# A change to a kernel

A Trainium2 kernel in raw Bass for eight cores. Each change is traced through the code before it is run; then its result is given, and at the end why.

## The inputs

From the reference program:

~~~python
kernel_name = 'mk_seq_postln_d1_jaxref_1024_f1c22a'
~~~

The reference program's inputs, by name, type and shape, before any split over the cores:

~~~text
L0_attn_src: float32 [2, 8192, 1024]
L0_attn_ln1_g: float32 [1024]
L0_attn_ln1_b: float32 [1024]
L0_attn_ln2_g: float32 [1024]
L0_attn_ln2_b: float32 [1024]
L0_attn_W1: float32 [1024, 4096]
L0_attn_b1: float32 [4096]
L0_attn_W2: float32 [4096, 1024]
L0_attn_b2: float32 [1024]
L0_ffn_Wg: float32 [8, 1024]
L0_ffn_bg: float32 [8]
L0_ffn_w1: float32 [8, 2048, 1024]
L0_ffn_w2: float32 [8, 1024, 1024]
~~~

## The kernel

This version passes the check below. Parts that the changes do not touch are left out, as marked.

~~~python
import numpy as np
import ml_dtypes
import concourse.bass as bass
import concourse.mybir as mybir
from concourse.bass_utils import run_bass_kernel_spmd
F32 = mybir.dt.float32
BF16 = mybir.dt.bfloat16
I32 = mybir.dt.int32
U32 = mybir.dt.uint32
AF = mybir.ActivationFunctionType
ALU = mybir.AluOpType
AX = mybir.AxisListType
NCORES = 8
T = 2048
HALO = 256
TH = T + 2 * HALO
D = 1024
DC = 8
H = 16
S = 8192
DFF = 4096
NHC = DFF // 128
NT = T // 128
NKT = TH // 128
NB = NT // 2
E = 8
MDFF = 2048
LN_EPS = 1e-5
CAP = 640
CT = CAP // 128
CH = CAP // 2
NSLOT = E * CAP
ROW = 1088
BIG = 4096.0
W_CT = 512
W_F = 520
W_S = 528
W_T = 536
PRE = (0, 1, 2, 4, 6)
NOS = 5
SBUF_BASE = 16512
SBUF_END = 229376 - 64
class Ctr:
    def __init__(self, nc, name):
        self.h = nc.alloc_semaphore(name)
        self.n = 0
    def inc(self, instr, k=1):
        instr.then_inc(self.h, k)
        self.n += k
        return (self.h, self.n)
    def now(self):
        return (self.h, self.n)
class Bump:
    def __init__(self, lo, hi):
        self.at, self.hi = lo, hi
    def take(self, nbytes):
        o = (self.at + 31) // 32 * 32
        self.at = o + nbytes
        assert self.at <= self.hi, (self.at, self.hi)
        return o
class Builder:
    def __init__(self):
        nc = self.nc = bass.Bass("TRN2", target_bir_lowering=False)
        assert nc.sbuf_base <= SBUF_BASE, nc.sbuf_base
        self.te, self.ve, self.se, self.sy, self.ge = nc.tensor, nc.vector, nc.scalar, nc.sync, nc.gpsimd
# ... lines 66 to 74 left out
        self.moe_entry()
    def wait(self, eng, *toks):
        for tok in toks:
            if tok is None:
                continue
            h, n = tok
            key = (eng.engine, id(h))
            if self.seen.get(key, 0) >= n:
                continue
            self.seen[key] = n
            eng.wait_ge(h, n)
    def dram(self):
        nc = self.nc
        def ext(name, shape, dt=F32):
            return nc.dram_tensor(name, shape, dt, kind="ExternalInput").ap()
        self.d_srcTB = ext("srcTB", [NKT, 128, DC, 128])
        self.d_srcP = ext("srcP", [TH, D])
        self.d_w1 = ext("w1", [D, DFF])
        self.d_w2 = ext("w2", [DFF, D])
# ... lines 94 to 104 left out
        self.d_out = nc.dram_tensor("out", [T, D], F32, kind="ExternalOutput").ap()
        self.d_y = nc.dram_tensor("y_d", [T, D], F32, kind="Internal").ap()
        self.d_acc = nc.dram_tensor("acc_d", [T, D], F32, kind="Internal").ap()
        self.d_pw1 = nc.dram_tensor("pw1_d", [len(PRE), 128, DC, MDFF], BF16, kind="Internal").ap()
        self.d_pw2 = nc.dram_tensor("pw2_d", [len(PRE), 128, DC, D], BF16, kind="Internal").ap()
        self.d_xg = nc.dram_tensor("xg_d", [NSLOT, ROW // 2], I32, kind="Internal").ap()
    def sbuf(self):
        nc = self.nc
        def at(name, shape, dt, off):
            return nc.alloc_sbuf_tensor_at(name, shape, dt, offset=off).ap()
        cb = Bump(SBUF_BASE, SBUF_BASE + 4352)
        def con(name, shape, dt):
            n = int(np.prod(shape[1:])) * (2 if dt == BF16 else 4)
            return at(name, shape, dt, cb.take(n))
        self.IDENT = con("ident_s", [128, 128], BF16)
# ... lines 120 to 127 left out
        self.VONES = con("vones_s", [128, NKT], BF16)
# ... lines 129 to 142 left out
        self.RD = [con(f"rd{k}_s", [128, 6], F32) for k in range(2)]
# ... lines 144 to 163 left out
        RO = W2O + 65536
        self.W1 = at("w1_s", [128, DC, DFF], BF16, W1O)
        self.W2 = at("w2_s", [128, NHC, D], BF16, W2O)
        nb = Bump(RO, SBUF_END)
# ... lines 168 to 173 left out
        RA = nb.at
        a = Bump(RA, SBUF_END)
        self.SRCB = at("srcb", [128, 7, DC, 128], BF16, a.take(7 * 2048))
        self.VTOK = at("vtok", [128, 7, H, 65], BF16, a.take(7 * 2080))
        self.SF = at("sf", [128, 6, D], F32, a.take(6 * 4096))
        x = Bump(W2O + 49152, W2O + 65536)
        self.ES = at("es", [128, 4, 1280], BF16, x.take(4 * 2560))
        self.TMP = at("tmpa", [128, 2, 384], F32, x.take(2 * 1536))
# ... lines 182 to 220 left out
        self.PS = nc.alloc_psum_tensor("ps", [128, 8, 512], F32).ap()
        self.PSB = self.PS.bitcast(BF16)
    def sems(self):
        nc = self.nc
        self.sT, self.sV, self.sS, self.sP = (Ctr(nc, "s_" + x) for x in "tvsp")
        self.cC = Ctr(nc, "c_const")
        self.cI = Ctr(nc, "c_ident")
        self.cKa, self.cKb = Ctr(nc, "c_ka"), Ctr(nc, "c_kb")
        self.cFa, self.cFb = Ctr(nc, "c_fa"), Ctr(nc, "c_fb")
        self.cB2 = Ctr(nc, "c_b2")
        self.cPW = [Ctr(nc, f"c_pw{k}") for k in range(len(PRE))]
        self.cSF = [Ctr(nc, f"c_sf{k}") for k in range(6)]
        self.cK = [Ctr(nc, f"c_k{k}") for k in range(7)]
        self.cYS = [Ctr(nc, f"c_ys{k}") for k in range(3)]
        self.cW1 = Ctr(nc, "c_w1")
        self.cW2 = Ctr(nc, "c_w2")
# ... lines 237 to 251 left out
    def preload_set(self, name):
        from concourse.hw_specs import get_activation_tables
        names = list(get_activation_tables(self.nc.m.arch).keys())
        self.se.add_instruction(mybir.InstLoadActFuncSet(
            name=self.nc.get_next_instruction_name(), act_func_set_id=names.index(name),
            ins=[], outs=[]))
    def stats(self, k, src):
        ve, sV = self.ve, self.sV
        ve.bn_stats(self.ST[k][:, 0:6], src[:, 0:512])
        self.wait(ve, sV.inc(ve.bn_stats(self.ST[k][:, 6:12], src[:, 512:1024])))
        self.wait(ve, sV.inc(ve.bn_aggr(self.MV[k], self.ST[k])))
        return sV.inc(ve.tensor_scalar_add(self.VE[k], self.MV[k][:, 1:2], LN_EPS))
    def rstd(self, k, v_ve):
        self.wait(self.ge, v_ve)
        return self.sP.inc(self.ge.tensor_tensor(self.RS[k], self.VE[k], self.MH, ALU.pow))
    def load_key(self, kt, *free):
        ge = self.ge
        self.wait(ge, *free)
        self.k_tok[kt] = self.cK[kt % 7].inc(ge.dma_start(out=self.SRCB[:, kt % 7], in_=self.d_srcTB[kt]), 16)
    def load_sf(self, kt, *free):
        sy = self.sy
        self.wait(sy, *free)
        self.sf_tok[kt] = self.cSF[kt % 6].inc(
            sy.dma_start(out=self.SF[:, (kt + 4) % 6], in_=self.d_srcP[128 * kt:128 * kt + 128, :]), 16)
    def build_v(self, kt, *free):
        ge, sl = self.ge, kt % 7
        self.wait(ge, *free)
        self.wait(ge, self.sf_tok[kt], self.v_const)
        ge.tensor_copy(self.VTOK[:, sl, :, 64:65], self.VONES[:, kt:kt + 1].unsqueeze(1).broadcast_to([128, H, 1]))
        self.vt_tok[kt] = self.sP.inc(ge.tensor_copy(
            self.VTOK[:, sl, :, 0:64], self.SF[:, (kt + 4) % 6].rearrange("p (h d) -> p h d", h=H)))
    def load_w(self, i):
        if i < 8:
            r = self.d_w1.rearrange("(c p) n -> p c n", p=128)
            self.w1_tok = self.cW1.inc(self.ge.dma_start(out=self.W1[:, i, :], in_=r[:, i, :]), 16)
        else:
            j = 4 * (i - 8)
            r = self.d_w2.rearrange("(c p) n -> p c n", p=128)
            self.w2_tok = self.cW2.inc(self.ge.dma_start(out=self.W2[:, j:j + 4, :], in_=r[:, j:j + 4, :]), 16)
    def prologue(self):
        te, ve, se, sy, ge = self.te, self.ve, self.se, self.sy, self.ge
        self.k_tok, self.sf_tok, self.vt_tok = {}, {}, {}
        for c, hp in ((self.cKa, 0), (self.cKb, 4)):
            tok = c.inc(ge.dma_start(out=self.SRCB[:, 0:5, hp:hp + 4, :],
                                     in_=self.d_srcTB[0:5, :, hp:hp + 4, :].rearrange("k p c n -> p k c n")), 16)
            if hp == 0:
                self.ka_tok = tok
        for kt in range(5):
            self.k_tok[kt] = self.cKb.now()
        v_ident = self.cI.inc(sy.dma_start(out=self.IDENT, in_=self.d_ident), 16)
        self.cC.inc(sy.dma_start(out=self.VONES, in_=self.d_vones), 16)
        self.v_const = self.cC.inc(sy.dma_start(out=self.TRI, in_=self.d_tri), 16)
        rows = self.d_srcP[0:640, :].rearrange("(k p) n -> p k n", p=128)
        for c, lo in ((self.cFa, 0), (self.cFb, 512)):
            c.inc(sy.dma_start(out=self.SF[:, 4:6, lo:lo + 512], in_=rows[:, 0:2, lo:lo + 512]), 16)
            c.inc(sy.dma_start(out=self.SF[:, 0:3, lo:lo + 512], in_=rows[:, 2:5, lo:lo + 512]), 16)
        for kt in range(5):
            self.sf_tok[kt] = self.cFb.now()
        self.load_sf(5)
        self.wait(ge, self.v_const)
        for kt in range(5):
            ge.tensor_copy(self.VTOK[:, kt, :, 64:65], self.VONES[:, kt:kt + 1].unsqueeze(1).broadcast_to([128, H, 1]))
        for half, c in ((0, self.cFa), (1, self.cFb)):
            self.wait(ge, c.now())
            for kt in range(5):
                tok = self.sP.inc(ge.tensor_copy(
                    self.VTOK[:, kt, 8 * half:8 * half + 8, 0:64],
                    self.SF[:, (kt + 4) % 6, 512 * half:512 * half + 512].rearrange("p (h d) -> p h d", h=8)))
                if half == 0:
                    self.va_tok = tok
                else:
                    self.vt_tok[kt] = tok
            if half == 0:
                self.load_key(5)
        self.load_key(6)
        for kt in (6, 7):
            self.load_sf(kt, self.vt_tok[kt - 6])
        ve.memset(self.ONESF, 1.0)
        ve.memset(self.ONESB, 1.0)
        ve.memset(self.MH, -0.5)
        ve.memzero(self.CZ)
        ve.memset(self.CO, 1.0)
        self.wait(ve, v_ident)
        v_id = self.sV.inc(ve.tensor_copy(self.IDENTF, self.IDENT))
        self.preload_set("exp_and_others")
        self.wait(te, self.ka_tok)
        t = self.sT.inc(te.matmul(self.PS[:, 0, :], self.SRCB[0:64, 2, 0, :], self.SRCB[0:64, 0:4, 0, :],
                                  start=True, stop=True))
        self.wait(ve, t)
        v = self.sV.inc(ve.tensor_reduce(self.MROW, self.PS[:, 0, :], AX.X, ALU.max))
        self.wait(te, v, v_id)
        t = self.sT.inc(te.matmul(self.PS[0:1, 1, 0:128], self.MROW, self.IDENTF, is_transpose=True,
                                  start=True, stop=True))
        self.wait(ve, t)
        v = self.sV.inc(ve.tensor_reduce(self.MROW[0:1, :], self.PS[0:1, 1, 0:128], AX.X, ALU.max))
        self.wait(te, v)
        t = self.sT.inc(te.matmul(self.PS[:, 1, 0:1], self.ONESF, self.MROW[0:1, :], start=True, stop=True))
        self.wait(ve, t)
        self.v_negm = self.sV.inc(ve.tensor_scalar(self.NEGM, self.PS[:, 1, 0:1], -1.0, 24.0, ALU.mult, ALU.add))
    def attention(self):
        te, ve, se, sy, ge = self.te, self.ve, self.se, self.sy, self.ge
        sT, sV, sS = self.sT, self.sV, self.sS
        PS, ES = self.PS, self.ES
        NU = NT * 8
        t_qk, t_pv, s_ex, v_mk, v_ev = {}, {}, {}, {}, {}
        self.wait(se, self.v_negm)
        self.wait(ve, self.v_const)
        self.wait(te, self.v_negm)
        tri = self.TRI.unsqueeze(1).broadcast_to([128, 2, 2, 128])
        def qk(n):
            i, hp = divmod(n, 8)
            b0 = 3 * (n % 2)
            if i > 0 or hp == 4:
                self.wait(te, *(self.k_tok[i + j] for j in range(5)))
            if n >= 2:
                self.wait(te, s_ex[n - 2])
            mm = t_e4 = None
            for j, hf in ((4, 0), (1, 1), (0, 0), (2, 1), (1, 0), (3, 1), (2, 0), (4, 1), (3, 0), (0, 1)):
                col = 896 * hf + 128 * j
                if (j, hf) == (0, 1):
                    self.wait(te, t_e4)
                mm = te.matmul(PS[:, b0 + col // 512, col % 512:col % 512 + 128],
                               self.SRCB[64 * hf:64 * hf + 64, (i + j) % 7, hp, :],
                               self.SRCB[64 * hf:64 * hf + 64, (i + 2) % 7, hp, :],
                               start=True, stop=True)
                if t_e4 is None:
                    t_e4 = sT.inc(mm)
            t_qk[n] = sT.inc(mm)
        def ex(n):
            b0 = 3 * (n % 2)
            self.wait(se, t_qk[n])
            if n >= 4:
                self.wait(se, t_pv[n - 4])
            src = bass.AP(PS.tensor, PS.offset + 512 * b0, [[4096, 128], [896, 2], [1, 640]])
            s_ex[n] = sS.inc(se.activation(ES[:, n % 4, :].rearrange("p (h k) -> p h k", h=2), src, AF.Exp,
                                           bias=self.NEGM))
        def mask(n):
            self.wait(ve, s_ex[n])
            e = bass.AP(ES.tensor, ES.offset + (n % 4) * 1280, [[5120, 128], [640, 2], [512, 2], [1, 128]])
            v_mk[n] = sV.inc(ve.tensor_mul(e, e, tri))
        def group(n):
            i, hp = divmod(n, 8)
            return 3 * i + hp // 3
        def pv(n):
            i, hp = divmod(n, 8)
            g = group(n)
            bank = 6 + g % 2
            if i == 0 and hp == 0:
                self.wait(te, self.va_tok)
            if i > 0 or hp == 4:
                self.wait(te, *(self.vt_tok[i + j] for j in range(5)))
            if hp % 3 == 0 and g >= 2:
                self.wait(te, v_ev[g - 2])
            self.wait(te, v_mk[n])
            mm = None
            for hf in range(2):
                c0 = 65 * (2 * (hp % 3) + hf)
                for j in range(5):
                    mm = te.matmul(PS[:, bank, c0:c0 + 65],
                                   ES[:, n % 4, 640 * hf + 128 * j:640 * hf + 128 * j + 128],
                                   self.VTOK[:, (i + j) % 7, 2 * hp + hf, :],
                                   start=(j == 0), stop=(j == 4))
            t_pv[n] = sT.inc(mm)
        def load_consts():
            for out, in_ in ((self.SUT, self.d_sut), (self.B1T, self.d_b1T), (self.MISC, self.d_misc),
                             (self.WG, self.d_wgT.rearrange("(c p) e -> p c e", p=128)),
                             (self.BG, self.d_bg.broadcast_to([128, E]))):
                self.c2_tok = self.cG1.inc(sy.dma_start(out=out, in_=in_), 16)
            self.cG1.inc(sy.dma_start(out=self.G1, in_=self.d_rows[0:1, :].broadcast_to([128, D])), 16)
            self.g1_tok = self.cG1.inc(sy.dma_start(out=self.B1, in_=self.d_rows[1:2, :].broadcast_to([128, D])), 16)
        def evict(n):
            i, hp = divmod(n, 8)
            if hp not in (2, 5, 7):
                return
            g = group(n)
            bank, k = 6 + g % 2, g % 2
            h0 = 6 * (hp // 3)
            nh = 6 if hp != 7 else 4
            p = PS[:, bank, 0:65 * nh].rearrange("p (h c) -> p h c", c=65)
            self.wait(ve, t_pv[n])
            self.wait(ve, sV.inc(ve.reciprocal(self.RD[k][:, 0:nh], p[:, :, 64])))
            tmp = self.TMP[:, k, 0:64 * nh].rearrange("p (h c) -> p h c", c=64)
            v_ev[g] = sV.inc(ve.tensor_mul(tmp, p[:, :, 0:64],
                                           self.RD[k][:, 0:nh].unsqueeze(2).broadcast_to([128, nh, 64])))
            self.wait(ve, v_ev[g], self.sf_tok[i + 2], self.vt_tok[i + 2])
            y = self.SF[:, i % 6, 64 * h0:64 * (h0 + nh)]
            v = sV.inc(ve.tensor_add(y, y, self.TMP[:, k, 0:64 * nh]))
            if hp == 7:
                self.wait(sy, v)
                self.ys_tok[i] = self.cYS[i % 3].inc(
                    sy.dma_start(out=self.d_y[128 * i:128 * i + 128, :], in_=self.SF[:, i % 6]), 16)
                if i == 0:
                    load_consts()
                if i >= 1 and i + 7 < NKT:
                    self.load_sf(i + 7, self.ys_tok[i - 1])
                if i in (3, 4):
                    self.load_u(i - 3)
# ... lines 449 to 451 left out
        for n in range(NU + 4):
            if n < NU:
                qk(n)
                ex(n)
            if 0 <= n - 1 < NU:
                mask(n - 1)
            if 0 <= n - 2 < NU:
                pv(n - 2)
            if 0 <= n - 4 < NU:
                evict(n - 4)
            if n % 8 == 3 and n < NU:
                i = n // 8
                if i + 5 < NKT:
                    self.build_v(i + 5, t_pv[8 * (i - 1) - 1] if i >= 2 else None)
                if i >= 1 and i + 6 < NKT:
                    self.load_key(i + 6, t_qk[8 * i - 1])
                if i < 12:
                    self.load_w(i)
                elif i >= 14:
# ... lines 471 to 481 left out
            if n == NU:
                self.wait(te, s_ex[NU - 2])
                for t in (0, 1):
                    self.prep_ut(t, self.vt_tok[NKT - 1], bank=2 - t)
        self.t_attn = t_pv[NU - 1]
        self.s_attn = s_ex[NU - 1]
        self.v_attn = sV.now()
    def load_u(self, t, *free):
        sy = self.sy
        self.wait(sy, self.ys_tok[t], *free)
        self.u_tok[t] = self.cU[t % 4].inc(sy.dma_start(out=self.U[t % 4], in_=self.d_y[128 * t:128 * t + 128, :]), 16)
    def load_sb(self, t, *free):
        sy = self.sy
        self.wait(sy, *free)
        self.sbl_tok[t] = self.cSB[t % 2].inc(
            sy.dma_start(out=self.SB[t % 2], in_=self.d_srcP[HALO + 128 * t:HALO + 128 * t + 128, :]), 16)
    def add_sb(self, t):
        ve = self.ve
        self.wait(ve, self.sbl_tok[t], self.g2_tok)
        self.v_sba[t] = self.sV.inc(ve.tensor_add(self.SB[t % 2], self.SB[t % 2], self.B2L))
    def prep_stats(self, t):
        self.wait(self.ve, self.u_tok[t])
        k = t % 2
        self.p_r1[t] = self.rstd(k, self.stats(k, self.U[t % 4]))
    def prep_affine(self, t):
        ve, se, ge, sV = self.ve, self.se, self.ge, self.sV
        k, u = t % 2, self.U[t % 4]
        self.wait(ve, self.g1_tok)
        self.wait(ve, sV.inc(ve.scalar_tensor_tensor(u, u, self.MV[k][:, 0:1], self.G1, ALU.subtract, ALU.mult)))
        self.wait(ve, self.p_r1[t])
        self.v_u[t] = sV.inc(ve.scalar_tensor_tensor(u, u, self.RS[k], self.B1, ALU.mult, ALU.add))
    def prep_cast(self, t):
        se = self.se
        self.wait(se, self.v_u[t], self.t_ut.get(t - 1), self.vt_tok[NKT - 1])
        self.s_ub[t] = self.sS.inc(se.copy(self.UBF1 if t == 1 else self.UBF, self.U[t % 4]))
    def transpose8(self, src, *toks, bank=3):
        te = self.te
        self.wait(te, *toks)
        if bank == 3:
            self.wait(te, self.x_bank3)
        mm = None
        for dc in range(DC):
            mm = te.matmul(self.PSB[:, bank, 128 * dc:128 * dc + 128], src[:, 128 * dc:128 * dc + 128], self.IDENT,
                           is_transpose=True, start=True, stop=True)
        return self.sT.inc(mm)
    def prep_ut(self, t, *free, bank=3):
        se = self.se
        self.t_ut[t] = self.transpose8(self.UBF1 if t == 1 else self.UBF, self.s_ub[t], bank=bank)
        self.wait(se, self.t_ut[t], *free)
        c = 128 * (t % 2)
        self.s_ut[t] = self.sS.inc(
            se.copy(self.UT[:, :, c:c + 128], self.PSB[:, bank, :].rearrange("p (c n) -> p c n", c=DC)))
        if bank == 3:
            self.x_bank3 = self.s_ut[t]
    def post(self, t):
        ve, se, sy, sV = self.ve, self.se, self.sy, self.sV
        k, u = 2 + t % 2, self.U[t % 4]
        b = 4 + 2 * (t % 2)
        self.wait(ve, self.t_f2[t], self.s_ub[t])
        self.v_f2[t] = sV.inc(ve.tensor_add(u, u, self.PS[:, b:b + 2, :].rearrange("p b n -> p (b n)")))
        self.wait(ve, self.v_f2[t])
        p = self.rstd(k, self.stats(k, u))
        self.wait(ve, sV.inc(ve.scalar_tensor_tensor(u, u, self.MV[k][:, 0:1], self.G2, ALU.subtract, ALU.mult)))
        self.wait(ve, p, self.v_sba[t])
        self.v_sb[t] = sV.inc(ve.scalar_tensor_tensor(u, u, self.RS[k], self.SB[t % 2], ALU.mult, ALU.add))
        self.wait(ve, self.v_sb[t])
        p = self.rstd(k, self.stats(k, u))
        self.wait(ve, p)
        self.v_x1[t] = sV.inc(ve.tensor_scalar(u, u, self.MV[k][:, 0:1], self.RS[k], ALU.subtract, ALU.mult))
        self.wait(sy, self.v_x1[t])
        self.ac_tok[t] = self.cAC[t % 4].inc(sy.dma_start(out=self.d_acc[128 * t:128 * t + 128, :], in_=u), 16)
        if t + 2 < NT:
            self.load_sb(t + 2, self.v_sb[t])
    def hi_cast(self, t):
        se = self.se
        self.wait(se, self.v_x1[t], self.sc_tok.get(t - 2), self.xi_tok if t % 2 else None)
        self.s_hi[t] = self.sS.inc(se.copy(self.HI[t % 2][:, 0:D], self.U[t % 4]))
    def low(self, t):
        ve = self.ve
        self.wait(ve, self.s_hi[t], self.t_lo.get(t - 1))
        self.v_lo[t] = self.sV.inc(ve.tensor_sub(self.LO, self.U[t % 4], self.HI[t % 2][:, 0:D]))
    def gate_hi(self, t):
        se = self.se
        tok = self.transpose8(self.HI[t % 2], self.s_hi[t])
        self.wait(se, tok, self.t_glo.get(t - 1))
        self.x_bank3 = self.s_ht[t] = self.sS.inc(
            se.copy(self.HT, self.PSB[:, 3, :].rearrange("p (c n) -> p c n", c=DC)))
    def gate_lo(self, t):
        te, se = self.te, self.se
        self.wait(te, self.s_ht[t], self.v_cum.get(t - 1))
        mm = None
        for dc in range(DC):
            mm = te.matmul(self.PS[:, 2, 0:16], self.HT[:, dc, :], self.WGC[:, dc, :], start=(dc == 0), stop=False)
        t_h = self.sT.inc(mm)
        self.t_lo[t] = tok = self.transpose8(self.LO, self.v_lo[t])
        self.wait(se, tok, t_h)
        self.x_bank3 = self.s_lt[t] = self.sS.inc(
            se.copy(self.HT, self.PSB[:, 3, :].rearrange("p (c n) -> p c n", c=DC)))
    def gate_mm(self, t):
        te, ve, se, sV = self.te, self.ve, self.se, self.sV
        g, PS = self.G, self.PS
        self.wait(te, self.s_lt[t])
        mm = None
        for dc in range(DC):
            mm = te.matmul(PS[:, 2, 0:8], self.HT[:, dc, :], self.WGC[:, dc, 0:8], start=False, stop=(dc == DC - 1))
        self.t_glo[t] = self.sT.inc(mm)
        w = lambda ins: self.wait(ve, sV.inc(ins))
        iota = self.MISC[:, 0:16].rearrange("p (a e) -> p a e", a=2)
        self.wait(ve, self.t_glo[t])
        w(ve.tensor_add(g["l1"], PS[:, 2, 8:16], self.BG))
        w(ve.tensor_add(g["lg"], PS[:, 2, 0:8], g["l1"]))
        w(ve.max(g["srt"], g["lg"]))
        sV.inc(ve.tensor_sub(g["df"], g["srt"][:, 1:2], g["srt"][:, 0:1]))
        v_df = sV.now()
        self.wait(se, v_df)
        s_ex = self.sS.inc(se.activation(g["ex"], g["df"], AF.Exp))
        w(ve.max_index(g["ix"], g["srt"], g["lg"]))
        w(ve.tensor_copy(g["ixf"], g["ix"][:, 0:2]))
        w(ve.tensor_tensor(g["oh"], iota, g["ixf"].unsqueeze(2).broadcast_to([128, 2, E]), ALU.is_equal))
        v_ind = sV.inc(ve.tensor_add(g["ind"], g["oh"][:, 0, :], g["oh"][:, 1, :]))
        sV.inc(ve.tensor_tensor(g["mm"][:, 0:1], g["ixf"][:, 0:1], g["ixf"][:, 1:2], ALU.min))
        w(ve.tensor_tensor(g["mm"][:, 1:2], g["ixf"][:, 0:1], g["ixf"][:, 1:2], ALU.max))
        w(ve.tensor_tensor(g["ohm"], iota, g["mm"].unsqueeze(2).broadcast_to([128, 2, E]), ALU.is_equal))
        hii = self.HII[t % 2]
        hif = hii.bitcast(F32)
        self.wait(ve, self.sc_tok.get(t - 2), self.xi_tok if t % 2 else self.v_hi0)
        sV.inc(ve.tensor_scalar(hii[:, W_F:W_F + 16].rearrange("p (a e) -> p a e", a=2), g["ohm"],
                                self.MISC[:, 32 + t:33 + t], BIG, ALU.mult, ALU.add))
        sV.inc(ve.tensor_scalar(hii[:, W_T:W_T + 1], self.MISC[:, 32 + t:33 + t], BIG, None, ALU.add))
        self.wait(ve, s_ex)
        w(ve.tensor_scalar_add(g["df"], g["ex"], 1.0))
        w(ve.reciprocal(g["w"][:, 0:1], g["df"]))
        w(ve.tensor_mul(g["w"][:, 1:2], g["ex"], g["w"][:, 0:1]))
        w(ve.tensor_mul(g["ow"], g["oh"], g["w"].unsqueeze(2).broadcast_to([128, 2, E])))
        w(ve.tensor_add(self.CTALL[:, t, :], g["ow"][:, 0, :], g["ow"][:, 1, :]))
        sV.inc(ve.tensor_copy(hif[:, W_CT:W_CT + 8], self.CTALL[:, t, :]))
        self.v_ind[t] = v_ind
    def gate_cnt(self, t):
        te, ve, ge, sV = self.te, self.ve, self.ge, self.sV
        g, PS = self.G, self.PS
# ... lines 622 to 628 left out
        w(ve.tensor_add(g["sl"], PS[:, 2, 16:24], self.BASEC))
# ... lines 630 to 638 left out
    def ffn(self):
        te, ve, se, sy, ge = self.te, self.ve, self.se, self.sy, self.ge
        sT, sV, sS = self.sT, self.sV, self.sS
# ... lines 642 to 653 left out
        self.cB2.inc(sy.dma_start(out=self.B2F, in_=self.d_rows[4:5, :].broadcast_to([3, D])), 16)
# ... lines 655 to 668 left out
        lo = self.LO[0:3, :]
        self.wait(ve, self.cB2.now())
        for k in range(3):
            self.wait(ve, sV.inc(ve.tensor_copy(lo, self.B2F)))
# ... lines 673 to 680 left out
        def clear_lists():
            self.wait(se, v_in)
            self.xi_tok = self.cXI.inc(se.dma_start(
                out=self.d_xg.rearrange("(t p) c -> p t c", p=128),
                in_=self.HII[1].unsqueeze(1).broadcast_to([128, NSLOT // 128, ROW // 2])), 16)
# ... lines 686 to 688 left out
        precast = self.precast_list()
        s_h = {}
        for b in range(NB):
# ... lines 692 to 696 left out
            for hc in range(NHC):
# ... lines 698 to 707 left out
                s_h[n] = sS.inc(se.activation(self.HQ[:, hc, :], self.PS[:, bank, 0:256], AF.Relu,
                                              bias=self.B1T[:, hc:hc + 1]))
                self.t_f1end = t1
                if b == 0 and hc == 20:
                    clear_lists()
                if b > 0:
                    if hc == 0:
# ... lines 715 to 734 left out
                    if hc == 28:
                        self.add_sb(ta)
                        self.add_sb(tb)
                    if hc == 4 and precast:
                        precast.pop(0)()
                if more and hc == 15:
                    if b > 0:
                        self.load_u(na, self.ac_tok[pa], self.s_hi[pa], self.v_lo[pa])
                        self.load_u(nb, self.ac_tok[pb], self.s_hi[pb], self.v_lo[pb])
                if more and hc == 22:
                    self.prep_stats(na)
                    self.prep_affine(na)
                if more and hc == 26:
                    self.prep_stats(nb)
                    self.prep_affine(nb)
            self.wait(te, self.w2_tok, v_b2, self.v_attn)
            if not more:
                self.early_expert_loads()
            for k, t in enumerate((ta, tb)):
# ... lines 754 to 761 left out
                for hc in range(NHC):
# ... lines 763 to 770 left out
                    if more and k == 0:
                        if hc == 2:
                            self.prep_cast(na)
                        if hc == 8:
                            self.prep_ut(na, self.t_f1end)
                        if hc == 16:
                            self.prep_cast(nb)
                        if hc == 22:
                            self.prep_ut(nb)
                    if k == 1:
                        if hc == 4 and precast:
                            precast.pop(0)()
                        if hc == 22:
                            self.hi_cast(ta)
                            self.low(ta)
                        if not more and hc == 25:
                            self.gate_hi(ta)
                        if not more and hc == 28:
                            self.gate_lo(ta)
                self.t_f2[t] = sT.inc(mm)
        while precast:
            precast.pop(0)()
        ta, tb = NT - 2, NT - 1
        self.post(tb)
        self.gate_mm(ta)
# ... lines 796 to 803 left out
    def early_expert_loads(self):
        self.e1_tok, self.e2_tok = {}, {}
        self.load_w1e(0, self.t_f1end)
    def precast_list(self):
        ge = self.ge
        def part(x, w, lo, hi):
            def go():
                src, dst = ((self.d_mw1, self.d_pw1), (self.d_mw2, self.d_pw2))[w]
                self.pw_tok[x] = self.cPW[x].inc(ge.dma_start(
                    out=dst[x][:, lo:hi, :],
                    in_=src[PRE[x]].rearrange("(c p) n -> p c n", p=128)[:, lo:hi, :]), 16)
            return go
# ... lines 816 to 820 left out
    def moe_entry(self):
        nc = self.nc
        te, ve, se, sy, ge = self.te, self.ve, self.se, self.sy, self.ge
        sV = self.sV
        g = self.G
        self.preload_set("silu_and_others")
        self.wait(ve, sV.now())
        self.wait(ve, sV.inc(ve.tensor_sub(g["sl"], self.BASEC, self.MISC[:, 24:32])))
        self.wait(ve, sV.inc(ve.tensor_reduce(g["df"], g["sl"], AX.X, ALU.max)))
        v_fl = sV.inc(ve.tensor_scalar(self.FLAG, g["df"], float(CAP), None, ALU.is_gt))
        for eng in (te, ve, se, sy, ge):
            self.wait(eng, v_fl)
        over = nc.values_load(self.FLAG[0:1, 0:1], min_val=0, max_val=1, skip_runtime_bounds_check_because="written as 0 or 1 by is_gt")
        with nc.If(over > 0):
# ... lines 835 to 837 left out
        with nc.Else():
            self.sparse()
    def load_w1e(self, e, *free):
        if e in PRE:
            self.wait(self.sy, self.pw_tok[PRE.index(e)], *free)
            self.e1_tok[e] = self.cE1[e % 2].inc(
                self.sy.dma_start(out=self.W1E[e % 2], in_=self.d_pw1[PRE.index(e)]), 16)
            return []
        def part(c):
            def go():
                self.wait(self.ge, *free)
                self.e1_tok[e] = self.cD1[e % 2].inc(self.ge.dma_start(
                    out=self.W1E[e % 2][:, c:c + 2, :],
                    in_=self.d_mw1[e].rearrange("(c p) n -> p c n", p=128)[:, c:c + 2, :]), 16)
            return go
        return [part(c) for c in (0, 2, 4, 6)]
    def load_w2e(self, e, *free):
        if e in PRE:
            self.wait(self.sy, self.pw_tok[PRE.index(e)], *free)
            self.e2_tok[e] = self.cE2[e % 2].inc(
                self.sy.dma_start(out=self.W2E[e % 2], in_=self.d_pw2[PRE.index(e)]), 16)
            return
        self.wait(self.ge, *free)
        self.e2_tok[e] = self.cD2[e % 2].inc(self.ge.dma_start(
            out=self.W2E[e % 2], in_=self.d_mw2[e].rearrange("(c p) n -> p c n", p=128)), 16)
    def sparse(self):
        te, ve, se, sy, ge = self.te, self.ve, self.se, self.sy, self.ge
        sT, sV, sS, sP = self.sT, self.sV, self.sS, self.sP
        PS, PSB = self.PS, self.PSB
        xg_tok, ga_tok, gs_tok, os_tok = {}, {}, {}, {}
        t_xt, s_xt, t_w1, t_w2, v_y, v_o = {}, {}, {}, {}, {}, {}
        end_b = (self.t_f2end, self.v_cum[NT - 1], self.s_lt[NT - 1], self.sc_tok[NT - 1], self.sc_tok[NT - 2],
                 *(self.ac_tok[t] for t in range(NT - 4, NT)))
        def load_xg(e, *free):
            self.wait(sy, *free)
            xg_tok[e] = self.cXG[e % 2].inc(sy.dma_start(
                out=self.XGI[e % 2],
                in_=self.d_xg[CAP * e:CAP * e + CAP, :].rearrange("(t p) c -> p t c", p=128)), 16)
# ... lines 876 to 998 left out
                    def finish(gi=gi, sl=sl, q=q, p_r=p_r, k=k, t=t, e=e):
                        o = gi % NOS
                        self.wait(ve, p_r, os_tok.get(gi - NOS))
                        v_o[gi] = sV.inc(ve.tensor_scalar(self.OS[o], self.GA[sl], self.MV[q][:, 0:1], self.RS[q],
                                                          ALU.subtract, ALU.mult))
                        self.wait(ge, v_o[gi])
                        os_tok[gi] = self.cOS[o].inc(ge.indirect_dma_start(
                            out=self.d_out, out_offset=bass.IndirectOffsetOnAxis(ap=self.XGI[k][:, t, W_S + e:W_S + e + 1], axis=0),
                            in_=self.OS[o], in_offset=None, bounds_check=self.r_tok, oob_is_err=False), 16)
# ... lines 1008 to 1021 left out
        for c in self.cGS:
            self.wait(ge, c.now())
    def dense(self):
        nc = self.nc
        te, ve, se, sy, ge = self.te, self.ve, self.se, self.sy, self.ge
        fT, fV, fS, fP = (Ctr(nc, "f_" + x) for x in "tvsp")
        fD, fO = Ctr(nc, "f_d"), Ctr(nc, "f_o")
        PS, PSB = self.PS, self.PSB
# ... lines 1030 to 1032 left out
        for eng in (te, ve, se, sy, ge):
            self.wait(eng, *end_b)
        self.wait(ge, *self.e1_tok.values(), *self.e2_tok.values())
        W1E, W2E = self.W1E[0], self.W2E[0]
        o_tok = t_end = v_end = None
        for c in range(4):
            rows = self.d_acc[512 * c:512 * c + 512, :].rearrange("(t p) n -> p t n", p=128)
            self.wait(ge, t_end, v_end, o_tok)
            fD.inc(ge.dma_start(out=self.FX, in_=rows), 16)
            self.wait(ge, fD.now())
            d_x = fD.inc(ge.dma_start(out=self.FY, in_=rows), 16)
            self.wait(te, d_x)
            for t in range(4):
                if t:
                    self.wait(te, fS.now())
                mm = None
                for dc in range(DC):
# ... lines 1050 to 1052 left out
                fS.inc(se.copy(self.FXT[:, :, 128 * t:128 * t + 128],
                               PSB[:, 0, :].rearrange("p (c n) -> p c n", c=DC)))
            self.wait(te, fS.now())
            for e in range(E):
                self.wait(ge, t_end, v_end, d_x)
                fD.inc(ge.dma_start(out=W1E, in_=self.d_mw1[e].rearrange("(c p) n -> p c n", p=128)), 16)
                self.wait(ge, fD.now())
                d_w = fD.inc(ge.dma_start(out=W2E, in_=self.d_mw2[e].rearrange("(c p) n -> p c n", p=128)), 16)
                self.wait(te, d_w, v_end)
                for j in range(DC):
                    if j:
                        self.wait(te, fV.now())
                    mm = None
                    for x in range(2):
# ... lines 1067 to 1071 left out
                    if j:
                        self.wait(se, fV.now())
                    s = fS.inc(se.activation(self.FSG, PS[:, 0, :], AF.Silu))
                    self.wait(ve, s, tt)
                    fV.inc(ve.tensor_mul(self.FA[:, j, :], self.FSG, PS[:, 1, :]))
                self.wait(te, fV.now())
                for t in range(4):
                    if t:
                        self.wait(te, fV.now())
                    mm = None
                    for hf in range(2):
# ... lines 1083 to 1104 left out
_NC_CACHE = {}
def get_nc():
    if "nc" not in _NC_CACHE:
        _NC_CACHE["nc"] = Builder().nc
    return _NC_CACHE["nc"]
def make_inputs(core, X):
    bf = ml_dtypes.bfloat16
    b, t0 = core // 4, 2048 * (core % 4)
    src = np.asarray(X["L0_attn_src"][b], np.float32)
    pad = np.zeros((TH, D), np.float32)
    lo, hi = max(0, t0 - HALO), min(S, t0 + T + HALO)
    pad[lo - (t0 - HALO):hi - (t0 - HALO)] = src[lo:hi]
    srcTB = np.ascontiguousarray(pad.reshape(NKT, 128, DC, 128).transpose(0, 3, 2, 1))
    inside = (np.arange(TH) + t0 - HALO >= 0) & (np.arange(TH) + t0 - HALO < S)
    vones = inside.reshape(NKT, 128).T.astype(np.float32).astype(bf)
    k = np.arange(128)[:, None]
# ... lines 1121 to 1123 left out
    misc[:, 0:16] = np.tile(np.arange(8), 2)[None, :]
    misc[0:3, 16:19] = np.eye(3)
    misc[:, 24:32] = (np.arange(8) * CAP)[None, :]
    misc[:, 32:48] = np.arange(16)[None, :] * 128 + np.arange(128)[:, None] - BIG
    f = lambda n: np.asarray(X[n], np.float32)
    return {
        "srcTB": srcTB,
        "srcP": pad,
        "w1": np.ascontiguousarray(f("L0_attn_W1")),
        "w2": np.ascontiguousarray(f("L0_attn_W2")),
# ... lines 1134 to 1146 left out
def kernel(**inputs):
    nc = get_nc()
    in_maps = [make_inputs(c, inputs) for c in range(NCORES)]
    res = run_bass_kernel_spmd(nc, in_maps, core_ids=list(range(NCORES)))
    out = np.empty((2, S, D), np.float32)
    for c in range(NCORES):
        b, t0 = c // 4, 2048 * (c % 4)
        out[b, t0:t0 + T] = np.asarray(res.results[c]["out"])
    return out
~~~

## The check

Each version is built for the chip and then run in the instruction-level simulator with its race detector on. The run must end, and the outputs must be finite and agree with the reference within bounds. A version can fail by a data race, a semaphore race, a deadlock, NaN or inf, wrong values, a read of memory that it has not written, or a refusal by the build. The simulator fills memory that was never written with NaN and refuses most reads of bytes that still belong to an earlier tile.

## Change 1, to the kernel above

~~~diff
--- before.py
+++ after.py
@@ -36,7 +36,7 @@
 W_F = 520
 W_S = 528
 W_T = 536
-PRE = (0, 1, 2, 4, 6)
+PRE = (0, 1, 3, 5)
 NOS = 5
 SBUF_BASE = 16512
 SBUF_END = 229376 - 64
@@ -87,7 +87,6 @@
         nc = self.nc
         def ext(name, shape, dt=F32):
             return nc.dram_tensor(name, shape, dt, kind="ExternalInput").ap()
-        self.d_srcTB = ext("srcTB", [NKT, 128, DC, 128])
         self.d_srcP = ext("srcP", [TH, D])
         self.d_w1 = ext("w1", [D, DFF])
         self.d_w2 = ext("w2", [DFF, D])
@@ -174,7 +173,7 @@
         RA = nb.at
         a = Bump(RA, SBUF_END)
         self.SRCB = at("srcb", [128, 7, DC, 128], BF16, a.take(7 * 2048))
-        self.VTOK = at("vtok", [128, 7, H, 65], BF16, a.take(7 * 2080))
+        self.VTOK = at("vtok", [128, 7, 8, 130], BF16, a.take(7 * 2080))
         self.SF = at("sf", [128, 6, D], F32, a.take(6 * 4096))
         x = Bump(W2O + 49152, W2O + 65536)
         self.ES = at("es", [128, 4, 1280], BF16, x.take(4 * 2560))
@@ -225,12 +224,10 @@
         self.sT, self.sV, self.sS, self.sP = (Ctr(nc, "s_" + x) for x in "tvsp")
         self.cC = Ctr(nc, "c_const")
         self.cI = Ctr(nc, "c_ident")
-        self.cKa, self.cKb = Ctr(nc, "c_ka"), Ctr(nc, "c_kb")
         self.cFa, self.cFb = Ctr(nc, "c_fa"), Ctr(nc, "c_fb")
         self.cB2 = Ctr(nc, "c_b2")
         self.cPW = [Ctr(nc, f"c_pw{k}") for k in range(len(PRE))]
         self.cSF = [Ctr(nc, f"c_sf{k}") for k in range(6)]
-        self.cK = [Ctr(nc, f"c_k{k}") for k in range(7)]
         self.cYS = [Ctr(nc, f"c_ys{k}") for k in range(3)]
         self.cW1 = Ctr(nc, "c_w1")
         self.cW2 = Ctr(nc, "c_w2")
@@ -264,10 +261,18 @@
     def rstd(self, k, v_ve):
         self.wait(self.ge, v_ve)
         return self.sP.inc(self.ge.tensor_tensor(self.RS[k], self.VE[k], self.MH, ALU.pow))
-    def load_key(self, kt, *free):
-        ge = self.ge
-        self.wait(ge, *free)
-        self.k_tok[kt] = self.cK[kt % 7].inc(ge.dma_start(out=self.SRCB[:, kt % 7], in_=self.d_srcTB[kt]), 16)
+    def key_blocks(self, kt, hp, n, bank, col):
+        mm = None
+        for j in range(n):
+            mm = self.te.matmul(self.PSB[:, bank, col + 128 * j:col + 128 * j + 128],
+                                self.VTOK[:, kt % 7, hp + j, 1:129], self.IDENT,
+                                is_transpose=True, start=True, stop=True)
+        return self.sT.inc(mm)
+    def key_copy(self, eng, ctr, kt, hp, n, bank, col, *toks):
+        self.wait(eng, *toks)
+        dst = self.SRCB[:, kt % 7, hp:hp + n, :]
+        src = self.PSB[:, bank, col:col + 128 * n].rearrange("p (c k) -> p c k", c=n)
+        return ctr.inc(eng.tensor_copy(dst, src) if eng is self.ve else eng.copy(dst, src))
     def load_sf(self, kt, *free):
         sy = self.sy
         self.wait(sy, *free)
@@ -277,9 +282,9 @@
         ge, sl = self.ge, kt % 7
         self.wait(ge, *free)
         self.wait(ge, self.sf_tok[kt], self.v_const)
-        ge.tensor_copy(self.VTOK[:, sl, :, 64:65], self.VONES[:, kt:kt + 1].unsqueeze(1).broadcast_to([128, H, 1]))
+        ge.tensor_copy(self.VTOK[:, sl, :, 0:130:129], self.VONES[:, kt:kt + 1].unsqueeze(1).broadcast_to([128, 8, 2]))
         self.vt_tok[kt] = self.sP.inc(ge.tensor_copy(
-            self.VTOK[:, sl, :, 0:64], self.SF[:, (kt + 4) % 6].rearrange("p (h d) -> p h d", h=H)))
+            self.VTOK[:, sl, :, 1:129], self.SF[:, (kt + 4) % 6].rearrange("p (c n) -> p c n", c=8)))
     def load_w(self, i):
         if i < 8:
             r = self.d_w1.rearrange("(c p) n -> p c n", p=128)
@@ -291,13 +296,6 @@
     def prologue(self):
         te, ve, se, sy, ge = self.te, self.ve, self.se, self.sy, self.ge
         self.k_tok, self.sf_tok, self.vt_tok = {}, {}, {}
-        for c, hp in ((self.cKa, 0), (self.cKb, 4)):
-            tok = c.inc(ge.dma_start(out=self.SRCB[:, 0:5, hp:hp + 4, :],
-                                     in_=self.d_srcTB[0:5, :, hp:hp + 4, :].rearrange("k p c n -> p k c n")), 16)
-            if hp == 0:
-                self.ka_tok = tok
-        for kt in range(5):
-            self.k_tok[kt] = self.cKb.now()
         v_ident = self.cI.inc(sy.dma_start(out=self.IDENT, in_=self.d_ident), 16)
         self.cC.inc(sy.dma_start(out=self.VONES, in_=self.d_vones), 16)
         self.v_const = self.cC.inc(sy.dma_start(out=self.TRI, in_=self.d_tri), 16)
@@ -310,20 +308,17 @@
         self.load_sf(5)
         self.wait(ge, self.v_const)
         for kt in range(5):
-            ge.tensor_copy(self.VTOK[:, kt, :, 64:65], self.VONES[:, kt:kt + 1].unsqueeze(1).broadcast_to([128, H, 1]))
+            ge.tensor_copy(self.VTOK[:, kt, :, 0:130:129], self.VONES[:, kt:kt + 1].unsqueeze(1).broadcast_to([128, 8, 2]))
         for half, c in ((0, self.cFa), (1, self.cFb)):
             self.wait(ge, c.now())
             for kt in range(5):
                 tok = self.sP.inc(ge.tensor_copy(
-                    self.VTOK[:, kt, 8 * half:8 * half + 8, 0:64],
-                    self.SF[:, (kt + 4) % 6, 512 * half:512 * half + 512].rearrange("p (h d) -> p h d", h=8)))
-                if half == 0:
-                    self.va_tok = tok
-                else:
+                    self.VTOK[:, kt, 4 * half:4 * half + 4, 1:129],
+                    self.SF[:, (kt + 4) % 6, 512 * half:512 * half + 512].rearrange("p (c n) -> p c n", c=4)))
+                if half:
                     self.vt_tok[kt] = tok
             if half == 0:
-                self.load_key(5)
-        self.load_key(6)
+                self.va_tok = tok
         for kt in (6, 7):
             self.load_sf(kt, self.vt_tok[kt - 6])
         ve.memset(self.ONESF, 1.0)
@@ -334,7 +329,11 @@
         self.wait(ve, v_ident)
         v_id = self.sV.inc(ve.tensor_copy(self.IDENTF, self.IDENT))
         self.preload_set("exp_and_others")
-        self.wait(te, self.ka_tok)
+        self.wait(te, self.va_tok, v_ident)
+        t_k = [self.key_blocks(kt, 0, 4, kt, 0) for kt in range(5)]
+        self.k_half = [self.key_copy(*((ve, self.sV) if kt % 2 else (se, self.sS)), kt, 0, 4, kt, 0, t_k[kt])
+                       for kt in range(5)]
+        self.wait(te, *self.k_half)
         t = self.sT.inc(te.matmul(self.PS[:, 0, :], self.SRCB[0:64, 2, 0, :], self.SRCB[0:64, 0:4, 0, :],
                                   start=True, stop=True))
         self.wait(ve, t)
@@ -351,9 +350,9 @@
     def attention(self):
         te, ve, se, sy, ge = self.te, self.ve, self.se, self.sy, self.ge
         sT, sV, sS = self.sT, self.sV, self.sS
-        PS, ES = self.PS, self.ES
+        PS, PSB, ES = self.PS, self.PSB, self.ES
         NU = NT * 8
-        t_qk, t_pv, s_ex, v_mk, v_ev = {}, {}, {}, {}, {}
+        t_qk, t_pv, s_ex, v_mk, v_ev, t_kb, v_kc = {}, {}, {}, {}, {}, {}, {}
         self.wait(se, self.v_negm)
         self.wait(ve, self.v_const)
         self.wait(te, self.v_negm)
@@ -364,7 +363,11 @@
             if i > 0 or hp == 4:
                 self.wait(te, *(self.k_tok[i + j] for j in range(5)))
             if n >= 2:
-                self.wait(te, s_ex[n - 2])
+                self.wait(te, s_ex[n - 2], v_kc.get(n - 2))
+            kt = i + 5
+            if kt < NKT and 3 <= hp < 7:
+                self.wait(te, self.vt_tok[kt])
+                t_kb[n] = self.key_blocks(kt, 2 * (hp - 3), 2, b0 + 1, 256)
             mm = t_e4 = None
             for j, hf in ((4, 0), (1, 1), (0, 0), (2, 1), (1, 0), (3, 1), (2, 0), (4, 1), (3, 0), (0, 1)):
                 col = 896 * hf + 128 * j
@@ -385,6 +388,23 @@
             src = bass.AP(PS.tensor, PS.offset + 512 * b0, [[4096, 128], [896, 2], [1, 640]])
             s_ex[n] = sS.inc(se.activation(ES[:, n % 4, :].rearrange("p (h k) -> p h k", h=2), src, AF.Exp,
                                            bias=self.NEGM))
+        def second_halves():
+            self.wait(te, self.vt_tok[4])
+            for kts, bank, eng, ctr in (((0, 1), 7, se, sS), ((2, 3), 6, ve, sV), ((4,), 7, se, sS)):
+                if kts == (4,):
+                    self.wait(te, self.k_tok[0])
+                t = [self.key_blocks(kt, 4, 4, bank, 512 * (kt % 2)) for kt in kts][-1]
+                self.wait(eng, t)
+                dst = self.SRCB[:, kts[0]:kts[0] + len(kts), 4:8, :]
+                src = PSB[:, bank, 0:512 * len(kts)].rearrange("p (k c n) -> p k c n", k=len(kts), c=4)
+                tok = ctr.inc(eng.tensor_copy(dst, src) if eng is ve else eng.copy(dst, src))
+                for kt in kts:
+                    self.k_tok[kt] = tok
+        def key_part(n):
+            if n in t_kb:
+                i, hp = divmod(n, 8)
+                v_kc[n] = self.key_copy(ve, sV, i + 5, 2 * (hp - 3), 2, 3 * (n % 2) + 1, 256, t_kb[n], s_ex[n])
+                self.k_tok[i + 5] = v_kc[n]
         def mask(n):
             self.wait(ve, s_ex[n])
             e = bass.AP(ES.tensor, ES.offset + (n % 4) * 1280, [[5120, 128], [640, 2], [512, 2], [1, 128]])
@@ -402,14 +422,16 @@
                 self.wait(te, *(self.vt_tok[i + j] for j in range(5)))
             if hp % 3 == 0 and g >= 2:
                 self.wait(te, v_ev[g - 2])
+            if i == 0:
+                self.wait(te, self.k_tok[3], self.k_tok[4] if g == 1 else None)
             self.wait(te, v_mk[n])
             mm = None
             for hf in range(2):
-                c0 = 65 * (2 * (hp % 3) + hf)
+                c0 = 130 * (hp % 3) + 65 * hf
                 for j in range(5):
                     mm = te.matmul(PS[:, bank, c0:c0 + 65],
                                    ES[:, n % 4, 640 * hf + 128 * j:640 * hf + 128 * j + 128],
-                                   self.VTOK[:, (i + j) % 7, 2 * hp + hf, :],
+                                   self.VTOK[:, (i + j) % 7, hp, 65 * hf:65 * hf + 65],
                                    start=(j == 0), stop=(j == 4))
             t_pv[n] = sT.inc(mm)
         def load_consts():
@@ -427,12 +449,14 @@
             bank, k = 6 + g % 2, g % 2
             h0 = 6 * (hp // 3)
             nh = 6 if hp != 7 else 4
-            p = PS[:, bank, 0:65 * nh].rearrange("p (h c) -> p h c", c=65)
+            base, pairs = PS.offset + 512 * bank, nh // 2
+            sums = bass.AP(PS.tensor, base, [[4096, 128], [130, pairs], [129, 2]])
+            vals = bass.AP(PS.tensor, base + 1, [[4096, 128], [130, pairs], [64, 2], [1, 64]])
+            rd = self.RD[k][:, 0:nh].rearrange("p (c h) -> p c h", h=2)
             self.wait(ve, t_pv[n])
-            self.wait(ve, sV.inc(ve.reciprocal(self.RD[k][:, 0:nh], p[:, :, 64])))
-            tmp = self.TMP[:, k, 0:64 * nh].rearrange("p (h c) -> p h c", c=64)
-            v_ev[g] = sV.inc(ve.tensor_mul(tmp, p[:, :, 0:64],
-                                           self.RD[k][:, 0:nh].unsqueeze(2).broadcast_to([128, nh, 64])))
+            self.wait(ve, sV.inc(ve.reciprocal(rd, sums)))
+            tmp = self.TMP[:, k, 0:64 * nh].rearrange("p (c h d) -> p c h d", h=2, d=64)
+            v_ev[g] = sV.inc(ve.tensor_mul(tmp, vals, rd.unsqueeze(3).broadcast_to([128, pairs, 2, 64])))
             self.wait(ve, v_ev[g], self.sf_tok[i + 2], self.vt_tok[i + 2])
             y = self.SF[:, i % 6, 64 * h0:64 * (h0 + nh)]
             v = sV.inc(ve.tensor_add(y, y, self.TMP[:, k, 0:64 * nh]))
@@ -453,18 +477,20 @@
             if n < NU:
                 qk(n)
                 ex(n)
+            if n == 1:
+                second_halves()
             if 0 <= n - 1 < NU:
+                key_part(n - 1)
                 mask(n - 1)
             if 0 <= n - 2 < NU:
                 pv(n - 2)
             if 0 <= n - 4 < NU:
                 evict(n - 4)
+            if n % 8 == 0 and n < NU and n // 8 + 5 < NKT:
+                i = n // 8
+                self.build_v(i + 5, t_pv[8 * (i - 1) - 1] if i >= 2 else None)
             if n % 8 == 3 and n < NU:
                 i = n // 8
-                if i + 5 < NKT:
-                    self.build_v(i + 5, t_pv[8 * (i - 1) - 1] if i >= 2 else None)
-                if i >= 1 and i + 6 < NKT:
-                    self.load_key(i + 6, t_qk[8 * i - 1])
                 if i < 12:
                     self.load_w(i)
                 elif i >= 14:
@@ -708,7 +734,7 @@
                 s_h[n] = sS.inc(se.activation(self.HQ[:, hc, :], self.PS[:, bank, 0:256], AF.Relu,
                                               bias=self.B1T[:, hc:hc + 1]))
                 self.t_f1end = t1
-                if b == 0 and hc == 20:
+                if b == 0 and hc == 8:
                     clear_lists()
                 if b > 0:
                     if hc == 0:
@@ -735,18 +761,16 @@
                     if hc == 28:
                         self.add_sb(ta)
                         self.add_sb(tb)
-                    if hc == 4 and precast:
-                        precast.pop(0)()
-                if more and hc == 15:
-                    if b > 0:
+                    if hc == 26:
+                        for go in precast[2 * b - 2:2 * b]:
+                            go()
+                    if more and hc == 2:
                         self.load_u(na, self.ac_tok[pa], self.s_hi[pa], self.v_lo[pa])
+                    if more and hc == 15:
                         self.load_u(nb, self.ac_tok[pb], self.s_hi[pb], self.v_lo[pb])
                 if more and hc == 22:
                     self.prep_stats(na)
                     self.prep_affine(na)
-                if more and hc == 26:
-                    self.prep_stats(nb)
-                    self.prep_affine(nb)
             self.wait(te, self.w2_tok, v_b2, self.v_attn)
             if not more:
                 self.early_expert_loads()
@@ -773,13 +797,13 @@
                             self.prep_cast(na)
                         if hc == 8:
                             self.prep_ut(na, self.t_f1end)
-                        if hc == 16:
+                            self.prep_stats(nb)
+                            self.prep_affine(nb)
+                        if hc == 20:
                             self.prep_cast(nb)
-                        if hc == 22:
+                        if hc == 27:
                             self.prep_ut(nb)
                     if k == 1:
-                        if hc == 4 and precast:
-                            precast.pop(0)()
                         if hc == 22:
                             self.hi_cast(ta)
                             self.low(ta)
@@ -788,8 +812,6 @@
                         if not more and hc == 28:
                             self.gate_lo(ta)
                 self.t_f2[t] = sT.inc(mm)
-        while precast:
-            precast.pop(0)()
         ta, tb = NT - 2, NT - 1
         self.post(tb)
         self.gate_mm(ta)
@@ -1114,7 +1136,6 @@
     pad = np.zeros((TH, D), np.float32)
     lo, hi = max(0, t0 - HALO), min(S, t0 + T + HALO)
     pad[lo - (t0 - HALO):hi - (t0 - HALO)] = src[lo:hi]
-    srcTB = np.ascontiguousarray(pad.reshape(NKT, 128, DC, 128).transpose(0, 3, 2, 1))
     inside = (np.arange(TH) + t0 - HALO >= 0) & (np.arange(TH) + t0 - HALO < S)
     vones = inside.reshape(NKT, 128).T.astype(np.float32).astype(bf)
     k = np.arange(128)[:, None]
@@ -1127,7 +1148,6 @@
     misc[:, 32:48] = np.arange(16)[None, :] * 128 + np.arange(128)[:, None] - BIG
     f = lambda n: np.asarray(X[n], np.float32)
     return {
-        "srcTB": srcTB,
         "srcP": pad,
         "w1": np.ascontiguousarray(f("L0_attn_W1")),
         "w2": np.ascontiguousarray(f("L0_attn_W2")),
~~~

### Trace

1. Hunks in order.
- `PRE` shrinks to (0, 1, 3, 5); `d_pw1`, `d_pw2` and `cPW` follow `len(PRE)`.
- `d_srcTB`, `cKa`, `cKb`, `cK` and `load_key` are removed.
- `VTOK` becomes [128, 7, 8, 130], still 2080 B per slot.
- New `key_blocks` (PE transposes of VTOK into PSB) and `key_copy` (PSB to SRCB).
- `build_v` and the prologue write ones at columns 0 and 129, values at 1:129.
- The prologue transposes keys 0-4, chunks 0:4, into banks 0-4.
- `qk` gains a wait on `v_kc[n-2]` and transposes into bank `b0+1`.
- New `second_halves` (banks 7, 6, 7) and `key_part`.
- `pv` gains `k_tok` waits and new column expressions; `evict` gets new access patterns.
- `build_v` moves to `n % 8 == 0`.
- `ffn`: `clear_lists`, precast, `load_u`, `prep_*` move.
- `make_inputs` drops `srcTB`.
Lines of `precast_list`, `__init__`, `attention` 449-451 and 471-481, and parts of `ffn` are left out.

2. Layout. Chunk c holds [1, head 2c, head 2c+1, 1]. `pv` reads `65*hf:65*hf+65`: hf 0 gives sum then values, hf 1 values then sum. Per pair, the sums sit at 0 and 129, matching `[130, pairs], [129, 2]`. Values sit at 1..64 and 65..128, matching `base + 1, [64, 2], [1, 64]`. Three pairs use 390 of 512 columns. The maths agrees with the old form.

3. Operand legality. `VTOK[..., 1:129]` starts 2 bytes past a word. The Trainium skill, "SBUF — State Buffer", asks only for element-size alignment, and bf16 meets it. The transposes write bf16 runs of 128 starting at even columns, so each pair is an aligned word. `vals` is an fp32 PSUM read with three free dims and is the only PSUM input of `tensor_mul`. `key_copy` runs on VectorE or ScalarE, both of which read PSUM.

4. Prologue. TensorE waits `va_tok` (the last half-0 copy) and `v_ident`; it reads only columns 1:129 of chunks 0:4. Each `key_copy` waits `t_k[kt]` and has its own bank. `self.wait(te, *self.k_half)` precedes the matmul into bank 0 and all later ones. `k_tok` is empty until `second_halves`; its first reader is `pv(0)` at n = 2, and `second_halves` runs at n = 1. No missing key.

5. `second_halves`. `vt_tok[4]` is the last half-1 copy on GpSimd, covering keys 0-4. Bank 7 takes keys 0 and 1 at bf16 columns 0 and 512; ScalarE copies after `t`. Key 4 reuses bank 7 after `self.wait(te, self.k_tok[0])`. `pv(0)` writes bank 6 after `k_tok[3]`, the VectorE copy from bank 6. `pv(3)` (g = 1) writes bank 7 after `k_tok[4]`. `qk(4)` waits all five tokens before reading chunk 4. Both banks are handed over by a wait.

6. Do the key transposes in `qk` overlap the scores? hf 0 covers columns 0..639: bank `b0`, then `b0+1` fp32 0:128. hf 1 covers 896..1535: `b0+1` 384:512, then `b0+2`. The transposes cover bf16 256:512, that is fp32 128:256. `ex` reads `[896, 2], [1, 640]` and skips it. Every score matmul has `start=True, stop=True`, so cleared written-bits harm nothing. The bytes are disjoint.

7. Engines on bank `b0+1`. The Trainium skill, "PSUM — Partial Sum Buffer", forbids two engines on one bank and quadrant at once, even at disjoint columns. `key_part(n)` waits `t_kb[n]` and `s_ex[n]`, so VectorE reads after ScalarE, and `s_ex[n]` follows `t_qk[n]`. `qk(n+2)` waits `s_ex[n]` and `v_kc[n]`. For n = 3, `key_part(3)` is traced at trip 4, before `qk(5)`; for n = 6, at trip 7, before `qk(8)`. `qk(n+1)` uses the other three banks. Engine pairs are ordered.

8. Row tiles in `qk`. The same page warns that two TensorE writes from different row tiles into one bank collide. The scores use 64-row tiles, and the old code guards the one shared case: `(0, 1)` lands at column 896, bank `b0+1`, and waits `t_e4`, the `(4, 0)` write at column 512. The new transposes span all 128 rows and write `b0+1` directly ahead of `(4, 0)`, with no wait. A full-array matmul shares rows 0-63 with `(4, 0)`, so these are not disjoint row tiles of one tiling mode. Matmuls start and complete in program order, and `t_e4` therefore also puts `(0, 1)` after the transposes. Whether the detector treats a 128-row tile followed by a 64-row tile as a conflict, the Trainium skill does not say; this remains a risk, not a finding.

9. SRCB slot reuse. Key i+5 goes to slot (i+5) % 7, earlier held by key i-2, last read by `qk(8(i-2)+7)`. The write waits `t_kb[n]`, a later `sT` value. For i = 0 and 1, slots 5 and 6 are fresh. hp 3..6 write chunks 0:2 up to 6:8. `k_tok[i+5]` ends as `v_kc[8i+6]`, the highest of four `sV` values, and `qk(8i+8)` waits it. For i = 14, kt = 19 is the last key and `qk(120)` reads keys 15..19. `qk` of tile i reads slots i..i+4 only, so the written slot is not in use.

10. `build_v` at n = 8i. It needs `sf_tok[i+5]`: keys 5, 6, 7 come from the prologue, and `load_sf(i'+7)` comes from `evict(8i'+7)` at trip 8i'+11. For i = 3, key 8 is traced at trip 19, before 24; for i = 14, key 19 at trip 107, before 112. The overwritten VTOK slot held key i-2, last read by `pv(8(i-1)-1)`, which is the wait given; its transposes came earlier on `sT`. The SF slot (kt+4) % 6 is next written by `evict`, behind `vt_tok[i+2]`. Deadlock? `build_v(5)` follows the prologue copies on GpSimd; `load_sf(7)` waits `vt_tok[1]`, already issued. `qk(8i+3)` waits `vt_tok[i+5]`, whose load depends on `ys_tok[i-3]`, long before. No cycle.

11. Removed waits. `load_key` carried GpSimd's wait on `t_qk[8i-1]`, which guarded only SRCB; step 9 covers it. `load_w` writes W1 and W2 columns without using it.

12. Precast. b runs 1..7, so `precast[0:14]` executes and the final drain loop is gone. The list length is built in the left-out lines 816-820. At four parts per expert it would be 16, and entries 14 and 15 would never run. The old schedule offered 7 + 8 = 15 slots for five experts, which fits three parts each, giving 12 now. That agrees but is not proved by printed lines. `early_expert_loads` needs `pw_tok[0]`, set in early blocks.

13. `load_u(na)` at hc == 2 now sits under `b > 0`. It reads `ac_tok[pa]`, set by `post(pa)`; `s_hi[pa]` and `v_lo[pa]` come from the previous block at k == 1, hc == 22. The call to `post(pa)` lies under `if hc == 0:` in left-out lines or nearby; its place is not printed. The load carries the same three tokens as before.

14. `prep_stats(nb)` and `prep_affine(nb)` move to k == 0, hc == 8. They use stat slot `t % 2` = 1, while `post` uses 2 and 3. `prep_cast(nb)` waits `v_u[nb]` and `t_ut[na]`. `prep_ut(nb)` waits `x_bank3` on TensorE and `t_ut[nb]` on ScalarE, which is later than `t_f1end`, so UT is free. `clear_lists` keeps its `v_in` wait.

15. Weighing. No printed line gives a certain fault. Possible ones, in order met: a build error from an unset token (step 13), a bank conflict on `b0+1` (step 8), a missing precast part (step 12). The riskiest new access is the VectorE read of bank `b0+1` in `key_part`, closed by `s_ex[n]` before it and by `self.wait(te, s_ex[n - 2], v_kc.get(n - 2))` after it. The version is expected to pass.

Verdict before the run: it passes the check (chance of passing: 62 in 100).

### Result

The version passed the check.

## Why change 1 passed

A near version failed with a data race:

~~~text
PsumBankConflict: PSUM bank conflict (core 0): Activation READ(ps) and the earlier PE WRITE(ps) both use PSUM bank 7, partitions 0-31, and nothing orders them: the earlier instruction is PE instruction #51 and engine Activation is only synchronized with PE instructions through #47.
Prior Instruction I-288 :  PE Matmult out=[dt.bfloat16@ps_set+8064:[[8192, 128], [1, 128]]] in=[dt.bfloat16@ident_s_47_set:[[128, 128], [1, 128]], dt.bfloat16@vtok_107_set+1951:[[7280, 128], [1, 128]]] start_tensor_calc=True stop_tensor_calc=True is_transpose=True tile_size=(128, 128) tile_position=(0, 0)  update:S[s_t]++1
[cut]
~~~

From that version to this one:

~~~diff
--- before.py
+++ after.py
@@ -351,5 +351,5 @@
         te, ve, se, sy, ge = self.te, self.ve, self.se, self.sy, self.ge
         sT, sV, sS = self.sT, self.sV, self.sS
-        PS, ES = self.PS, self.ES
+        PS, PSB, ES = self.PS, self.PSB, self.ES
         NU = NT * 8
         t_qk, t_pv, s_ex, v_mk, v_ev, t_kb, v_kc = {}, {}, {}, {}, {}, {}, {}
@@ -390,12 +390,15 @@
                                            bias=self.NEGM))
         def second_halves():
-            free = None
             self.wait(te, self.vt_tok[4])
-            for kt in range(5):
-                eng, ctr = (ve, sV) if kt % 2 else (se, sS)
-                if kt >= 2:
-                    self.wait(te, self.k_tok[kt - 2])
-                t = self.key_blocks(kt, 4, 4, 7, 512 * (kt % 2))
-                self.k_tok[kt] = self.key_copy(eng, ctr, kt, 4, 4, 7, 512 * (kt % 2), t)
+            for kts, bank, eng, ctr in (((0, 1), 7, se, sS), ((2, 3), 6, ve, sV), ((4,), 7, se, sS)):
+                if kts == (4,):
+                    self.wait(te, self.k_tok[0])
+                t = [self.key_blocks(kt, 4, 4, bank, 512 * (kt % 2)) for kt in kts][-1]
+                self.wait(eng, t)
+                dst = self.SRCB[:, kts[0]:kts[0] + len(kts), 4:8, :]
+                src = PSB[:, bank, 0:512 * len(kts)].rearrange("p (k c n) -> p k c n", k=len(kts), c=4)
+                tok = ctr.inc(eng.tensor_copy(dst, src) if eng is ve else eng.copy(dst, src))
+                for kt in kts:
+                    self.k_tok[kt] = tok
         def key_part(n):
             if n in t_kb:
@@ -420,6 +423,6 @@
             if hp % 3 == 0 and g >= 2:
                 self.wait(te, v_ev[g - 2])
-            if g == 1:
-                self.wait(te, self.k_tok[3], self.k_tok[4])
+            if i == 0:
+                self.wait(te, self.k_tok[3], self.k_tok[4] if g == 1 else None)
             self.wait(te, v_mk[n])
             mm = None
~~~

The tightest place is `second_halves`, where TensorE and a copying engine share a PSUM bank. The rule comes from the Trainium skill, "PSUM — Partial Sum Buffer": two engines may not use one bank and quadrant at once, even at disjoint columns.

The near version put all five keys in bank 7 at `512 * (kt % 2)`, and each copy waited only for its own `t`. The message names I-288, a transpose to offset 8064 = 7 × 1024 + 512 + 3 × 128. Its source offset 1951 = 1040 + 7 × 130 + 1 is VTOK slot 1, chunk 7: the last transpose of key 1, PE #51. The Activation read was synchronized only through #47, four transposes earlier, which is the last transpose of key 0 (20 transposes and 3 matmuls in the prologue, 20 matmuls in `qk(0)` and `qk(1)`, then 4). The message as printed does not name the read. The ScalarE copy of key 0 is the read of bank 7 that waits for exactly that token; the copies of keys 2 and 4 wait for later ones.

Here `[...][-1]` takes the token of the group's last transpose, and `self.wait(eng, t)` holds one copy for both keys. Keys 2 and 3 go to bank 6, key 4 waits `self.k_tok[0]`, and `pv` waits `self.k_tok[3]` before its first write to bank 6. Dropping that last wait was not run. The skill page records such collisions on trn2 as an error with wrong data; this version on a chip was not run.

The trace in hindsight. Step 5 decided it: the hand-over of banks 7 and 6 through `t`, `k_tok[0]`, `k_tok[3]` and `k_tok[4]`, though it never noted that `t` is the group's last token, and step 15 ranked `key_part` as riskier. Step 14 holds: `post` calls `stats` with `k = 2 + t % 2`. Step 4 is wrong in one detail: the first reader of `k_tok` is `second_halves` itself, in `self.wait(te, self.k_tok[0])`, after it has set that key. Step 13 guessed the wrong place for `post(pa)`: `hi_cast` reads `self.v_x1[t]`, which `post` sets, so with `s_hi[pa]` coming from the previous block `post(pa)` is traced there too, not under `if hc == 0:`. Steps 12 and 13 rested on left-out lines, and "three parts each" in step 12 was a guess. The pass settles that no token was unset, that the outputs agreed, and that the detector raised nothing at step 8; the 128-row then 64-row case on a chip was not run.

To carry over. When PE transposes are staged in two halves of one PSUM bank, check that each copy out waits for the last TensorE write to that bank, not only to its own columns, and that the bank's next writer waits for the copy.
